# Routed expert feed-forward, rotary attention, and a second routed expert pass

A Trainium2 kernel in raw Bass, and a series of changes to it. Each change is traced through the code, then its result is given.

The kernel runs a routed expert feed-forward over 32 token tiles, then layernorm and 16-head rotary attention per two-tile sequence, then a second routed expert pass that scatters to `out`. Attention is pipelined over 64 head groups: each engine walks the same step numbers `n` in its own instruction stream, and `seq(n, lead)` decides which sequence a stage handles at a step. Bank 7 of `PS` is shared by many Tensor results; `use7` numbers its uses, `filled7` counts writes by the Tensor engine and `emptied7` counts reads by Scalar and Vector. The second routing is done in three lots given by `ROUTE_LOTS`, partly while attention still runs: the chain is layernorm, `inverse_deviation`, logits, `one_hot`, `lot_seen`, `rank` on the Tensor engine, `lot_take` and `lot_place`, after which Pool scatters rows of `XX` to `slots`. Semaphores alone order the engines.

## The inputs

The reference program's inputs, by name, type and shape:

~~~text
L0_attn_x: float32 [16, 256, 128]
L0_attn_wq: float32 [128, 128]
L0_attn_wk: float32 [128, 128]
L0_attn_wv: float32 [128, 128]
L0_attn_wproj: float32 [128, 128]
L0_attn_g_rms: float32 [8]
L0_ffn_Wr: float32 [8, 128]
L0_ffn_br: float32 [8]
L0_ffn_W1: float32 [8, 512, 128]
L0_ffn_b1: float32 [8, 512]
L0_ffn_W2: float32 [8, 128, 512]
L0_ffn_b2: float32 [8, 128]
~~~

## The kernel

This version passes the check below. Parts that the changes do not touch are left out, as marked.

~~~python
import concourse.bass as bass
from concourse import mybir
from contextlib import ExitStack
import numpy as np
P = 128
SEQ_TILES = 2
N_SEQ = 16
N_TILES = N_SEQ * SEQ_TILES
T = SEQ_TILES * P
N_HEAD = 16
HD = P // N_HEAD
N_EXP = 8
D_FF = 512
FC = D_FF // P
EPS = 1e-5
S_TILES = N_TILES + N_EXP - 1
CH = 4
N_CHUNK = N_TILES // CH
GH = 4
N_GRP = N_HEAD // GH
R_XS = 7
R_WS = 3
R_YS = 4
LEAD = 5
SPLIT = 3 * HD
R_QK = 8
R_V = 5
MAX_LEAD = 6
QKT_LEAD = 7
FIRST = -20
N_LOT = 1 + N_CHUNK
ROW = P + 3
CAP = N_TILES * P + P
ROUTE_LOTS = ((0, 22), (22, 28), (28, 32))
NORM_AT = {60: 1}
INVERSE_AT = {51: 0, 61: 1}
LOGITS_AT = {61: 1}
HOT_AT = {53: 0, 61: 1}
SEEN_AT = {54: 0, 61: 1}
RANK_AT = {55: 0, 62: 1}
PLACE_AT = {56: 0, 62: 1}
TABLE_AT = 59
FULL = ROUTE_LOTS[0][1] - N_EXP + 1
TAIL = 64
SENT_LOT = 1
SPARE = N_TILES - ROUTE_LOTS[SENT_LOT][1] + 1
AHEAD = 7
DRAIN_FIRST = {0: (64,), 1: (65,)}
DRAIN_SECOND = {2: (66, 67), 3: (68,)}
LAST = {"norm": 4, "inverse": 5, "logits": 5, "hot": 5, "seen": 6, "rank": 8, "place": 7, "ends": 8, "table": 9}
XN4_LATE = -2
HIGH_AT = {-12: 0, -5: 1}
GATHER_STEP = [-14, -14, -10, -10, -9, -5, -3, -1, -6, -3, -2, 1, 2, 5, 6, 9, 10, 13, 14, 17, 18, 21, 22, 25]
def program(nc, x, wqkvT, wpT, g_rms, wrT, br, w1T, b1, w2T, b2,
            ident, before, ones, expert_rank, tile_start, rope_cos, rope_sin, out):
    F32, F32R, I32, BF16 = mybir.dt.float32, mybir.dt.float32r, mybir.dt.int32, mybir.dt.bfloat16
    ALU, ACT, AX = mybir.AluOpType, mybir.ActivationFunctionType, mybir.AxisListType.X
    ds = bass.ds
    rows = nc.dram_tensor("rows", [N_TILES * P, P + 2], F32).ap()
    slots = nc.dram_tensor("slots", [N_EXP * CAP + P, ROW], F32).ap()
    mid = nc.dram_tensor("mid", [S_TILES * P, P], F32).ap()
# ... lines 62 to 64 left out
    with ctx:
        def sb(name, shape, dt=F32):
            return ctx.enter_context(nc.sbuf_tensor(name, shape, dt))
        def pb(name, shape=(P, 512), dt=F32):
            return ctx.enter_context(nc.psum_tensor(name, list(shape), dt))
        def sem(name):
            return ctx.enter_context(nc.semaphore(name))
        XX = sb("XX", [P, N_TILES, ROW])
        X, Rstd, NegMr, Id = XX[:, :, 0:P], XX[:, :, P], XX[:, :, P + 1], XX[:, :, P + 2].bitcast(I32)
        XN = sb("XN", [P, 2 * SEQ_TILES, P])
# ... lines 75 to 86 left out
        I = sb("I", [P, P])
# ... lines 88 to 153 left out
        XT = Sq[:].rearrange("p u q t d -> p u (q t d)")
# ... lines 155 to 160 left out
        HL = sb("HL", [P, 2, 2, SEQ_TILES, N_HEAD, 4, HD], F32R)
# ... lines 162 to 168 left out
        PS = pb("PS", [P, 8, 512])
# ... lines 170 to 182 left out
        wr_sum = sem("wr_sum")
        unit_ready = sem("unit_ready")
        wr_centred = sem("wr_centred")
        wpT_ps = sem("wpT_ps")
        wpT_ready = sem("wpT_ready")
        wpr_ps = sem("wpr_ps")
        wpr_ready = sem("wpr_ready")
        std_ready = sem("std_ready")
        logit_in = sem("logit_in")
        xr_ready = sem("xr_ready")
        x2_in = [sem(f"x2_in{u}") for u in range(R_XS)]
        sent_out = sem("sent_out")
        sent_ready = sem("sent_ready")
        lot_out = [sem(f"lot_out{i}") for i in range(len(ROUTE_LOTS))]
        lot_ready = sem("lot_ready")
        lg_terms = sem("lg_terms")
        lg_ready = sem("lg_ready")
        offs_ready = sem("offs_ready")
        xnT_ps = sem("xnT_ps")
        xnT_ready = sem("xnT_ready")
        logits_ps = sem("logits_ps")
        totals_ready = sem("totals_ready")
        counts_ps = sem("counts_ps")
        slots_ready = sem("slots_ready")
        at_col = sem("at_col")
        at_tile = sem("at_tile")
        ids_ready = sem("ids_ready")
        tok_ps = sem("tok_ps")
        tok_ready = sem("tok_ready")
        rows_out = [sem(f"rows_out{c}") for c in range(N_CHUNK)]
        b1_ps = sem("b1_ps")
        b1_ready = sem("b1_ready")
# ... lines 215 to 253 left out
        N_ALL = N_SEQ * N_GRP
        N_CONST = 15
        END = N_ALL + 5
        LOT = [None, slice(0, 2), slice(2, CH)] + [slice(CH * c, CH * c + CH) for c in range(1, N_CHUNK)]
        LN = [slice(0, N_TILES)] + LOT[1:] + [slice(a, b) for a, b in ROUTE_LOTS]
        STATS_AT = {(-15, -4, 1)[c - 1] if c < 4 else 8 * c - 26: c + 2 for c in range(1, N_CHUNK)}
        ROOT_AT = {(-14, -3, 2)[c - 1] if c < 4 else 8 * c - 23: c + 2 for c in range(1, N_CHUNK)}
        POOL_LOTS = 6
        EARLY = 8
        GATHER_AT = {}
        for j in range(EARLY, N_TILES):
            GATHER_AT.setdefault(GATHER_STEP[j - EARLY], []).append(j)
        FILL = {-18: 40, -16: 1, -14: 4, -13: 0, -12: 3, -10: 4, -9: 3, -8: 3, -7: 4, -6: 3, -5: 2, -4: 2, -3: 1, -2: 2, -1: 1}
        def lot(j):
            return 1 if j < 2 else 2 + j // CH if j >= CH else 2
        HIGH, LOW = ((0, slice(0, 3, 2)), (1, slice(0, 2))), ((0, 1), (1, 2))
        def group(m):
            return 0 <= m < N_ALL
        def seq(n, lead):
            b, r = divmod(n + lead, N_GRP)
            return b if r == 0 and 0 <= b < N_SEQ else -1
        def score_bank(m, pair):
            return 4 if pair else 0 if m % 2 and group(m + MAX_LEAD) else 2
        def max_bank(m, pair):
            return 2 * ((m + pair) % 2)
# ... lines 279 to 295 left out
        def xt_bank(n):
            return n % 2 if n < S_TILES else 0
        def y_bank(n):
            return 6 + n % 2 if n < S_TILES else 1
        def tile_expert(k, t):
            return (Exp2I if k and t >= FULL else ExpI)[0:1, t:t + 1]
        def count(first, n, u):
            return len([t for t in range(first, n + 1) if t % R_YS == u])
        @block.sync
        def _(sp):
# ... lines 306 to 319 left out
            for g in range(N_GRP):
                for h in range(GH):
                    at = 2 * GH * HD * (g // 2) + 2 * HD * h + HD * (g % 2)
                    sp.dma_start(Wp[at:at + HD, 0:P], wpT[HD * (GH * g + h):HD * (GH * g + h + 1), :]).then_inc(wp_in, 16)
            sp.wait_ge(ln_shift, 1)
            for c in range(N_CHUNK):
                a, b = c * CH, (c + 1) * CH
# ... lines 327 to 332 left out
            for b in range(N_SEQ):
                sp.wait_ge(emptied7, use7["nmaxT", b])
                for g in range(N_GRP):
                    sp.dma_start(QkT[SPLIT:P:32, (N_GRP * b + g) % R_QK, 0, :].bitcast(F32),
# ... lines 337 to 343 left out
            sp.wait_ge(offs_ready, 1)
            sp.wait_ge(lot_out[0], 16 * ROUTE_LOTS[0][1])
            for t in range(AHEAD):
                fetch_tile(t)
            sp.wait_ge(sent_ready, 1)
            for e in range(N_EXP):
                first = sp.value_load(SentI[0:1, e:e + 1], min_val=0, max_val=N_EXP * CAP - SPARE * P)
                sp.dma_start(slots[ds(first, SPARE * P), :].rearrange("(a p) r -> p a r", p=P),
                             Sent[:].unsqueeze(1).to_broadcast([P, SPARE, ROW])).then_inc(sent_out, 16)
            for t in range(AHEAD, FULL):
                fetch_tile(t)
            sp.wait_ge(offs_ready, 2)
            for i in range(1, len(ROUTE_LOTS)):
                sp.wait_ge(lot_out[i], 16 * (ROUTE_LOTS[i][1] - ROUTE_LOTS[i][0]))
            for t in range(FULL, S_TILES):
                fetch_tile(t)
# ... lines 360 to 362 left out
        def _(pool):
            nc.gpsimd.iota(Col[:], [[1, P]], channel_multiplier=0, allow_small_or_imprecise_dtypes=True).then_inc(const_done, 1)
            nc.gpsimd.iota(TileCol[:], [[1, S_TILES]], channel_multiplier=0, allow_small_or_imprecise_dtypes=True).then_inc(const_done, 1)
            nc.gpsimd.iota(FromEnd[:], [[-1, N_TILES]], base=N_TILES, channel_multiplier=0, allow_small_or_imprecise_dtypes=True).then_inc(const_done, 1)
            nc.gpsimd.iota(Row[:], [[0, 1]], channel_multiplier=1, allow_small_or_imprecise_dtypes=True).then_inc(const_done, 1)
            nc.gpsimd.memset(Xs[:], 0.0).then_inc(const_done, 1)
            nc.gpsimd.memset(Smax[:], 0.0).then_inc(const_done, 1)
            nc.gpsimd.memset(HL[:, :, :, :, :, 3, :].rearrange("p u q t h d -> p (u q t h) d").bitcast(F32), 0.0).then_inc(const_done, 1)
            nc.gpsimd.memset(Vg[:], 0.0).then_inc(const_done, 1)
            nc.gpsimd.iota(Region[:], [[CAP, N_EXP]], channel_multiplier=0, allow_small_or_imprecise_dtypes=True).then_inc(const_done, 1)
            nc.gpsimd.iota(Id[:], [[P, N_TILES]], channel_multiplier=1).then_inc(const_done, 1)
            nc.gpsimd.memset(Sent[:], 0.0).then_inc(const_done, 1)
            pool.wait_ge(const_done, 11)
            nc.gpsimd.iota(Sent[:, P + 2:P + 3].bitcast(I32), [[0, 1]], base=N_TILES * P, channel_multiplier=0).then_inc(const_done, 1)
            nc.gpsimd.memset(Vg[:].rearrange("p u t k c -> p (u t k) c")[:, :, 0:GH * 32]
                             .rearrange("p n (h r) -> p n h r", r=32)[:, :, :, HD:HD + 1], 1.0).then_inc(const_done, 1)
            nc.gpsimd.memset(Zero[:], 0.0).then_inc(const_done, 1)
            nc.gpsimd.memset(HL[:, :, 1, :, :, 3, 0:1].rearrange("p u t h d -> p u (t h) d").bitcast(F32), 1.0).then_inc(const_done, 1)
            pool.wait_ge(const_done, N_CONST)
            def gather_all():
# ... lines 383 to 395 left out
            def place(i, j):
                if j == ROUTE_LOTS[i][0]:
                    pool.wait_ge(lot_ready, i + 1)
                    if i == SENT_LOT + 1:
                        pool.wait_ge(sent_out, 16 * (N_EXP + 1))
                pool.indirect_dma_start(
                    slots, bass.IndirectOffsetOnAxis(ap=SlotI[:, j:j + 1], axis=0),
                    XX[:, j, :], None,
                    bounds_check=N_EXP * CAP - 1, oob_is_err=False).then_inc(lot_out[i], 16)
            def scatter(t):
                n = S_TILES + t
                pool.wait_ge(y_ready, n + 1)
                pool.indirect_dma_start(
                    out, bass.IndirectOffsetOnAxis(ap=Xs[:, t % R_XS, P + 2:P + 3].bitcast(I32), axis=0),
                    Ys[:, n % R_YS, :], None,
                    bounds_check=N_TILES * P - 1, oob_is_err=False).then_inc(y_out[n % R_YS], 16)
            def fetch(j):
                pool.indirect_dma_start(
                    X[:, j, :], None, mid,
                    bass.IndirectOffsetOnAxis(ap=SlotI[:, j:j + 1], axis=0),
                    bounds_check=S_TILES * P - 1, oob_is_err=False).then_inc(mid_in[lot(j)], 16)
            def lot_layernorm(i):
                r = LN[i]
                pt, ps = nc.gpsimd.tensor_tensor, nc.gpsimd.tensor_scalar
                done = 3 * (i - POOL_LOTS)
                if i <= N_LOT:
                    pool.wait_ge(lot_stats, i)
                else:
                    pool.wait_ge(stats_done, N_CHUNK + r.stop // SEQ_TILES)
                pt(Dm[:, r], St[:, r, 1], St[:, r, 4], ALU.subtract)
                pt(Mean[:, r], St[:, r, 1], St[:, r, 4], ALU.add)
                pt(Var[:, r], St[:, r, 2], St[:, r, 5], ALU.add).then_inc(lot_terms, 1)
                pool.wait_ge(lot_terms, done + 1)
                pt(Dm[:, r], Dm[:, r], Dm[:, r], ALU.mult).then_inc(lot_terms, 1)
                ps(Mean[:, r], Mean[:, r], 0.5, None, ALU.mult)
                ps(Var[:, r], Var[:, r], 1.0 / P, EPS, ALU.mult, ALU.add)
                pool.wait_ge(lot_terms, done + 2)
                ps(Dm[:, r], Dm[:, r], 0.25, None, ALU.mult).then_inc(lot_terms, 1)
                pool.wait_ge(lot_terms, done + 3)
                pt(Var[:, r], Var[:, r], Dm[:, r], ALU.add).then_inc(ln_var, 1)
            gather_all()
            for u in range(R_YS):
                pool.wait_ge(y_kept[u], 16 * count(0, S_TILES - 1, u))
            for j in range(EARLY):
                fetch(j)
            pool.wait_ge(tables_ready, 1)
            def rope(b, tt):
                u = b % 2
                pool.wait_ge(emptied6, use6[f"qkv{tt}", b])
                if b >= 2:
                    pool.wait_ge(rn_ready, b - 1)
                if b >= 1:
                    pool.wait_ge(rot_ready, SEQ_TILES * (b - 1) + tt + 1)
                heads = QkRaw[:, u, tt, 0:2 * P].rearrange("p (q h d) -> p q h d", q=2, d=HD)
                nc.gpsimd.tensor_tensor(Rot[:, u, :, tt, :].rearrange("p q (h d) -> p q h d", d=HD), heads,
                                        RopeA[:, tt].unsqueeze(2).to_broadcast([P, 2, N_HEAD, HD]), ALU.mult)
                half = HD // 2
                swapped = RotB[:, :, tt, :].rearrange("p q (h d) -> p q h d", d=HD)
                for a, c in ((0, half), (half, 0)):
                    last = nc.gpsimd.tensor_tensor(swapped[:, :, :, a:a + half], heads[:, :, :, c:c + half],
                                                   RopeB[:, tt, :, a:a + half].unsqueeze(2).to_broadcast([P, 2, N_HEAD, half]),
                                                   ALU.mult)
                last.then_inc(rot_terms, 1)
                if tt == 1:
                    j = SEQ_TILES * b
                    pool.wait_ge(std_ready, lot(j))
                    nc.gpsimd.tensor_tensor(Lg[:, j:j + SEQ_TILES, :], QkRaw[:, u, :, 2 * P:2 * P + N_EXP],
                                            Std[:, j:j + SEQ_TILES].unsqueeze(2).to_broadcast([P, SEQ_TILES, N_EXP]),
                                            ALU.mult).then_inc(logit_in, 1)
                pool.wait_ge(rot_terms, 2 * b + tt + 1)
                nc.gpsimd.tensor_tensor(Rot[:, u, :, tt, :], Rot[:, u, :, tt, :], RotB[:, :, tt, :], ALU.add).then_inc(rot_ready, 1)
            def split(b):
                u = b % 2
                pool.wait_ge(rn_ready, b + 1)
                pool.wait_ge(hl_ready, b)
                if b >= 2:
                    pool.wait_ge(filled7, use7["qkT", N_GRP * (b - 2) + N_GRP - 1])
                n = SEQ_TILES * N_HEAD
                if b >= len(HIGH_AT):
# ... lines 475 to 482 left out
                    hl = HL[:, u, qk].rearrange("p t h s d -> p (t h) s d")
                    last = nc.gpsimd.tensor_tensor(hl[:, :, lo, :], Rn[:, u, n * qk:n * qk + n],
                                                   hl[:, :, 0, :].bitcast(F32), ALU.subtract)
                last.then_inc(hl_ready, 1)
            for n in range(FIRST, END):
                if STATS_AT.get(n - 1, 0) >= POOL_LOTS:
                    lot_layernorm(STATS_AT[n - 1])
                if seq(n, 16) >= 0:
                    rope(seq(n, 16), 0)
                if seq(n, 11) > 0:
                    split(seq(n, 11))
                if seq(n, 14) >= 0:
                    rope(seq(n, 14), 1)
                for j in GATHER_AT.get(n, ()):
                    fetch(j)
            lot_layernorm(N_LOT + 1)
            r = slice(*ROUTE_LOTS[0])
            shape = [P, r.stop - r.start, N_EXP]
            pool.wait_ge(ln_rstd, N_LOT + 2)
            nc.gpsimd.tensor_tensor(NegMr[:, r], Mean[:, r], Rstd[:, r], ALU.mult).then_inc(lg_terms, 1)
            pool.wait_ge(emptied7, use7["proj", r.stop // SEQ_TILES - 1])
            nc.gpsimd.tensor_tensor(Lg[:, r], Lg[:, r], Rstd[:, r].unsqueeze(2).to_broadcast(shape), ALU.mult).then_inc(lg_terms, 1)
            pool.wait_ge(lg_terms, 2)
            nc.gpsimd.tensor_scalar(NegMr[:, r], NegMr[:, r], -1.0, None, ALU.mult).then_inc(ln_shift, 1)
            nc.gpsimd.tensor_tensor(Lg[:, r], Lg[:, r], Br[:].unsqueeze(1).to_broadcast(shape), ALU.add).then_inc(lg_ready, 1)
            for i in range(2):
                for j in range(*ROUTE_LOTS[i]):
                    place(i, j)
            last = list(range(*ROUTE_LOTS[2]))
            for t in range(S_TILES):
                if t >= LAST["place"] and last:
                    place(2, last.pop(0))
                scatter(t)
        @block.tensor
        def _(pe):
            def turn_chunk(c, bank):
                for u in range(CH):
                    last = nc.tensor.transpose(PS[:, bank, u * P:(u + 1) * P], X[:, CH * c + u, :], I[:])
                last.then_inc(xnT_ps, 1)
            def logits(c, bank):
# ... lines 523 to 534 left out
            def rank(i):
                pe.wait_ge(emptied7, use7["rank", i] - 1)
                pe.wait_ge(totals_ready, i + 2)
                if i:
# ... lines 539 to 551 left out
            def experts(k):
                K0 = k * S_TILES
                def x_transpose(t):
                    n = K0 + t
                    pe.wait_ge(xr_ready, n + 1)
                    if n >= (1 if k else 2):
                        pe.wait_ge(xsT_ready, n if k else n - 1)
                    nc.tensor.transpose(PS[:, xt_bank(n), 0:P], Xr[:, n % 2, :], I[:]).then_inc(xsT_ps, 1)
                def up(t):
# ... lines 561 to 571 left out
                def down(t):
# ... lines 573 to 576 left out
                    if n >= (1 if k else 2):
                        pe.wait_ge(y_ready, n if k else n - 1)
                    for c in range(FC):
                        last = nc.tensor.matmul(PS[:, y_bank(n), 0:P], HsT[:, n % 2, c, :],
# ... lines 581 to 628 left out
            def project_qkv(b, tt):
                if tt == 0:
                    pe.wait_ge(emptied7, use7["turn", N_GRP * b - 17])
                if use6[f"qkv{tt}", b] > 1:
                    pe.wait_ge(emptied6, use6[f"qkv{tt}", b] - 1)
                nc.tensor.matmul(PS[:, 6, 0:3 * P + N_EXP], XnT[:, b % 2, tt * P:(tt + 1) * P], Wqkv[:],
                                 start=True, stop=True).then_inc(filled6, 1)
            def qk_transpose(m):
# ... lines 637 to 642 left out
                if before7 and before7[0][0] != "qkT":
                    pe.wait_ge(emptied7, use7["qkT", m] - 1)
                for qk in range(2):
                    for tt in range(SEQ_TILES):
# ... lines 647 to 649 left out
            def max_scores(m, pair):
                if pair == 0:
                    pe.wait_ge(emptied7, use7["qkT", m])
                if pair == 0 and m:
                    pe.wait_ge(smax_ready, 2 * m)
                if pair == 1 and group(m - MAX_LEAD):
                    pe.wait_ge(exp_ready, 2 * (m - MAX_LEAD) + 1)
                elif pair == 1 and m:
                    pe.wait_ge(smax_ready, 2 * m - 1)
                for tt in range(SEQ_TILES):
                    for h in (2 * pair, 2 * pair + 1):
                        rows = slice(32 * h, 32 * h + SPLIT)
                        last = nc.tensor.matmul(PS[:, max_bank(m, pair) + h % 2, tt * T:(tt + 1) * T],
                                                QkT[rows, m % R_QK, 0, tt * P:(tt + 1) * P],
                                                QkT[rows, m % R_QK, 1, :], start=True, stop=True)
                last.then_inc(smax_ps, 1)
            def max_transpose(b):
                pe.wait_ge(smax_ready, 2 * N_GRP * (b + 1))
                if not group(N_GRP * b - 2 + MAX_LEAD):
                    pe.wait_ge(emptied7, use7["nmaxT", b] - 1)
                for tt in range(SEQ_TILES):
                    last = nc.tensor.transpose(PS[:, 7, tt * P:(tt + 1) * P], Smax[:, b % 2, tt, :], I[:])
                last.then_inc(filled7, 1)
            def scores(m):
                b, g = divmod(m, N_GRP)
                pe.wait_ge(max_in[m % R_QK], 16 * (m // R_QK + 1))
                pe.wait_ge(smax_ready, min(2 * (m + MAX_LEAD - 1) + 1, 2 * N_ALL))
                if m:
                    pe.wait_ge(exp_ready, 2 * m)
                for c in range(SEQ_TILES):
                    for h in range(GH):
                        rows = slice(32 * h, 32 * h + SPLIT + 1)
                        last = nc.tensor.matmul(PS[:, score_bank(m, h // 2) + h % 2, c * T:(c + 1) * T],
                                                QkT[rows, m % R_QK, 1, c * P:(c + 1) * P],
                                                QkT[rows, m % R_QK, 0, :], start=True, stop=True)
                last.then_inc(score_ps, 1)
# ... lines 686 to 699 left out
            def y_transpose(b):
                pe.wait_ge(emptied6, use6["yu", 2 * b + 1])
                for tt in range(SEQ_TILES):
                    for p in range(2):
                        at = (2 * tt + p) * P
                        last = nc.tensor.transpose(PS[:, 7, at:at + P], YuT[:, (2 * b + p) % N_GRP, tt * P:(tt + 1) * P], I[:])
                last.then_inc(filled7, 1)
            def turn(n):
                b, c = seq(n, -7), seq(n, 17)
                if b >= 0:
                    pe.wait_ge(emptied7, use7["yb", b])
                    for tt in range(SEQ_TILES):
                        last = nc.tensor.transpose(PS[:, 7, tt * P:(tt + 1) * P], Yn[:, tt, :], I[:])
# ... lines 713 to 717 left out
            def project(b):
                pe.wait_ge(emptied7, use7["turn", N_GRP * b + 7])
                if b == 0:
                    pe.wait_ge(wpr_ready, 1)
# ... lines 722 to 725 left out
            def fill(n):
                for _ in range(FILL.get(n, 0)):
                    nc.tensor.matmul(PS[:, 5, :], AtCol[:, 0, :], AtCol[:, 0:4, :].rearrange("p j d -> p (j d)"),
                                     start=True, stop=True)
            pe.wait_ge(wp_in, 16 * N_HEAD)
            pe.wait_ge(xsT_ready, S_TILES)
            nc.tensor.transpose(PS[:, 1, 0:P], Wp[:, 0:P], I[:]).then_inc(wpT_ps, 1)
            pe.wait_ge(wpT_ready, 1)
            nc.tensor.matmul(PS[:, 1, P:P + N_EXP], WpT[:], WrC, start=True, stop=True).then_inc(wpr_ps, 1)
            def step(n):
                fill(n)
                if group(n):
                    scores(n)
                if group(n + MAX_LEAD):
                    max_scores(n + MAX_LEAD, 0)
                if n >= min(RANK_AT):
                    for key in (("yb", seq(n, -5)), ("nmaxT", seq(n, 2)), ("proj", seq(n, -8)), ("turn", n), ("qkT", n + QKT_LEAD)):
                        if key in use7:
                            pe.wait_ge(emptied7, use7[key] - 1)
                            break
                if seq(n, -5) >= 0:
                    y_transpose(seq(n, -5))
                if seq(n, 2) >= 0:
                    max_transpose(seq(n, 2))
                if seq(n, -8) >= 0:
                    project(seq(n, -8))
                if ("turn", n) in use7:
                    turn(n)
                if group(n - 1):
                    values(n - 1)
                if group(n + QKT_LEAD) and not group(n - 1):
                    qk_transpose(n + QKT_LEAD)
                if group(n + MAX_LEAD):
                    max_scores(n + MAX_LEAD, 1)
                if group(n + QKT_LEAD) and group(n - 1):
                    qk_transpose(n + QKT_LEAD)
                if seq(n, 16) >= 0:
                    project_qkv(seq(n, 16), 0)
                if seq(n, 14) >= 0:
                    project_qkv(seq(n, 14), 1)
                if n in RANK_AT:
                    rank(RANK_AT[n])
# ... lines 768 to 771 left out
        def _(act):
            def copy(dst, src):
                return nc.scalar.activation(dst, src, ACT.Copy)
            def inverse_deviation(i):
# ... lines 776 to 778 left out
                act.wait_ge(ln_log, i + 1)
                nc.scalar.activation(Rstd[:, r], LnVar[:, r], ACT.Exp, scale=-0.5).then_inc(ln_rstd, 1)
                if 1 <= i <= N_LOT:
                    nc.scalar.activation(Std[:, r], LnVar[:, r], ACT.Exp, scale=0.5).then_inc(std_ready, 1)
# ... lines 783 to 860 left out
            def yu_copy(j):
                b = j // 2
                act.wait_ge(filled6, use6["yu", j])
                if b >= 2:
                    act.wait_ge(filled7, use7["yb", b - 2])
                copy(YuT[:, j % N_GRP, :], PS[:, 6, 0:T]).then_inc(emptied6, 1)
            def max_copy(b):
# ... lines 868 to 915 left out
            def step(n):
                if group(n):
                    exps(n, 0)
                if seq(n, 2) >= 0:
                    max_copy(seq(n, 2))
                if ("turn", n) in use7:
                    turn_copy(n)
                if group(n):
                    exps(n, 1)
                if group(n - 1) and n % 2 == 0:
                    yu_copy(n // 2 - 1)
                if group(n + QKT_LEAD):
                    qkT_copy(n + QKT_LEAD)
                if n in ROOT_AT:
                    inverse_deviation(ROOT_AT[n])
                if seq(n, 12) >= 0:
                    inverse_root(seq(n, 12))
                if seq(n, 16) >= 0:
                    qkv_copy(seq(n, 16), 0)
                if seq(n, 14) >= 0:
                    qkv_copy(seq(n, 14), 1)
                if n in HIGH_AT:
                    high(HIGH_AT[n])
                if n in INVERSE_AT:
                    inverse_deviation(N_LOT + 1 + INVERSE_AT[n])
# ... lines 941 to 946 left out
        def _(dve):
            def link(ins):
                links[0] += 1
                ins.then_inc(step_done, 1)
                dve.wait_ge(step_done, links[0])
            links = [0]
            tt_, ts_ = nc.vector.tensor_tensor, nc.vector.tensor_scalar
            def stats(r, done):
                for j in range(r.start, r.stop):
                    last = nc.vector.bn_stats(St[:, j, :], X[:, j, :])
                last.then_inc(done, 1)
            def layernorm(i):
                r = LN[i]
                if 1 <= i <= N_LOT:
                    dve.wait_ge(lot_stats, i)
                else:
                    dve.wait_ge(stats_done, N_CHUNK + (r.stop // SEQ_TILES if i else 0))
                tt_(Mean[:, r], St[:, r, 1], St[:, r, 4], ALU.add)
                tt_(Dm[:, r], St[:, r, 1], St[:, r, 4], ALU.subtract)
                link(tt_(Var[:, r], St[:, r, 2], St[:, r, 5], ALU.add))
                ts_(Mean[:, r], Mean[:, r], 0.5, None, ALU.mult)
                link(tt_(Dm[:, r], Dm[:, r], Dm[:, r], ALU.mult))
                link(nc.vector.scalar_tensor_tensor(out=Var[:, r], in0=Dm[:, r], scalar=P / 4.0, in1=Var[:, r],
                                                    op0=ALU.mult, op1=ALU.add))
                ts_(Var[:, r], Var[:, r], 1.0 / P, EPS, ALU.mult, ALU.add).then_inc(ln_var, 1)
            def row_shift(i):
                r = slice(*ROUTE_LOTS[i - 1]) if i else slice(0, N_TILES)
                dve.wait_ge(ln_rstd, N_LOT + 1 + i if i else 1)
                nc.vector.scalar_tensor_tensor(out=NegMr[:, r], in0=Mean[:, r], scalar=-1.0, in1=Rstd[:, r],
                                               op0=ALU.mult, op1=ALU.mult).then_inc(ln_shift, 1)
            def scaled_logits(r, logits):
                shape = [P, r.stop - r.start, N_EXP]
                link(tt_(Lg[:, r], logits, Rstd[:, r].unsqueeze(2).to_broadcast(shape), ALU.mult))
                link(tt_(Lg[:, r], Lg[:, r], Br[:].unsqueeze(1).to_broadcast(shape), ALU.add))
            def one_hot(r):
                shape = [P, r.stop - r.start, N_EXP]
                over_experts = lambda a: a.unsqueeze(2).to_broadcast(shape)
                ranks = Rank[:].unsqueeze(1).to_broadcast(shape)
                link(nc.vector.tensor_reduce(Mx[:, r], Lg[:, r], AX, ALU.max))
                link(tt_(Hot[:, r], Lg[:, r], over_experts(Mx[:, r]), ALU.is_ge))
                link(tt_(Lg[:, r], Hot[:, r], ranks, ALU.mult))
                link(nc.vector.tensor_reduce(Mx[:, r], Lg[:, r], AX, ALU.max))
                link(tt_(Hot[:, r], ranks, over_experts(Mx[:, r]), ALU.is_equal))
# ... lines 990 to 993 left out
            def slot_numbers(r):
                shape = [P, r.stop - r.start, N_EXP]
                link(tt_(Place[:, r], Seen[:, r], Base[:].unsqueeze(1).to_broadcast(shape), ALU.add))
                link(tt_(Place[:, r], Place[:, r], Hot[:, r], ALU.mult))
                link(nc.vector.tensor_reduce(SlotF[:, r], Place[:, r], AX, ALU.add))
                return nc.vector.tensor_copy(SlotI[:, r], SlotF[:, r])
# ... lines 1000 to 1004 left out
            def ends():
                link(nc.vector.tensor_tensor_scan(End[:], OneCol[:, 0:N_EXP], Pad[:], 0.0, ALU.mult, ALU.add))
# ... lines 1007 to 1015 left out
                link(nc.vector.tensor_reduce(OffF[:, a:b], ExpC[:, a:b], AX, ALU.add))
                link(tt_(OffF[:, a:b], OffF[:, a:b], Start[:, 0:b - a], ALU.add))
            def lot_logits(i):
                r = slice(*ROUTE_LOTS[i])
                row_shift(i + 1)
                dve.wait_ge(emptied7, use7["proj", r.stop // SEQ_TILES - 1])
                scaled_logits(r, Lg[:, r])
            def lot_seen(i):
                a, b = ROUTE_LOTS[i]
                link(seen(slice(a, b)))
                if i == 0:
                    run = nc.vector.tensor_copy(Run[:, 0, :], Seen[:, b - 1, :])
                else:
                    run = tt_(Run[:, i, :], Run[:, i - 1, :], Seen[:, b - 1, :], ALU.add)
                run.then_inc(totals_ready, 1)
            def lot_take(i):
                dve.wait_ge(filled7, use7["rank", i])
                if i == SENT_LOT:
                    tt_(SentI[:], PS[:, 7, N_EXP:2 * N_EXP], Region[:], ALU.add).then_inc(sent_ready, 1)
                else:
                    link(nc.vector.tensor_copy(Counts[:], PS[:, 7, N_EXP:2 * N_EXP]))
                nc.vector.scalar_tensor_tensor(out=Base[:], in0=PS[:, 7, 0:N_EXP], scalar=-1.0, in1=Region[:],
                                               op0=ALU.add, op1=ALU.add).then_inc(emptied7, 1)
            def lot_place(i):
                dve.wait_ge(emptied7, use7["rank", i])
                slot_numbers(slice(*ROUTE_LOTS[i])).then_inc(lot_ready, 1)
            def full_table():
                whole_tiles(Counts[:], False)
                ends()
                link(ts_(Gap[:], Pad[:], -1.0, float(CAP), ALU.mult, ALU.add))
                tile_experts(0, FULL, ExpI).then_inc(slots_ready, 1)
                dve.wait_ge(slots_ready, 2)
                tile_offsets(0, FULL)
                nc.vector.tensor_copy(OffI[:, 0:FULL], OffF[:, 0:FULL]).then_inc(offs_ready, 1)
                link(ts_(End[:], End[:], float(FULL * P), None, ALU.min))
                nc.vector.tensor_copy(Done[:, 0:1], End[:, 0:1])
                link(tt_(Done[:, 1:N_EXP], End[:, 1:N_EXP], End[:, 0:N_EXP - 1], ALU.subtract))
            def rest_ends():
                whole_tiles(Counts[:], True)
                link(tt_(Pad[:], Pad[:], Done[:, 0:N_EXP], ALU.subtract))
                ends()
                link(tt_(Gap[:], Done[:, 1:N_EXP + 1], Done[:, 0:N_EXP], ALU.subtract))
                link(tt_(Gap[:], Gap[:], Pad[:], ALU.subtract))
                link(ts_(Gap[:], Gap[:], float(CAP), None, ALU.add))
# ... lines 1060 to 1065 left out
            def route():
                every = slice(0, N_TILES)
                dve.wait_ge(logits_ps, N_CHUNK)
                dve.wait_ge(route_in, 16 * 5)
                scaled_logits(every, PS[:, 2, 0:N_TILES * N_EXP].rearrange("p (j e) -> p j e", e=N_EXP))
# ... lines 1071 to 1085 left out
                tt_(AtTile[:], TileCol[:].unsqueeze(1).to_broadcast(wide),
                    DivF[:].unsqueeze(2).to_broadcast(wide), ALU.is_equal).then_inc(at_tile, 1)
                dve.wait_ge(at_tile, 1)
                tt_(Ids[:, :, 0, :], AtTile[:], FromEnd[:].unsqueeze(2).to_broadcast(wide), ALU.mult).then_inc(ids_ready, 1)
                for a in range(0, N_TILES, N_TILES // 2):
                    b = a + N_TILES // 2
                    wide = [P, N_TILES // 2, P]
                    tt_(AtCol[:, a:b, :], Col[:].unsqueeze(1).to_broadcast(wide),
                        ModF[:, a:b].unsqueeze(2).to_broadcast(wide), ALU.is_equal).then_inc(at_col, 1)
                tile_experts(0, S_TILES, ExpI).then_inc(slots_ready, 1)
                dve.wait_ge(w_in, 16 * 8)
                ts_(B2[:], B2[:], 0.5, None, ALU.mult).then_inc(b2_ready, 1)
                dve.wait_ge(b2_ready, 1)
                dve.wait_ge(b1_ready, 1)
                dve.wait_ge(tok_ps, 1)
                link(nc.vector.tensor_copy(TokLo[:], PS[:, 3, S_TILES:2 * S_TILES]))
                link(nc.vector.scalar_tensor_tensor(out=TokF[:], in0=PS[:, 3, 0:S_TILES], scalar=-float(P), in1=TokLo[:],
                                                    op0=ALU.mult, op1=ALU.add))
                ts_(TokI[:], TokF[:], float(N_TILES * P), None, ALU.add).then_inc(tok_ready, 1)
            def experts(k):
                K0 = k * S_TILES
# ... lines 1107 to 1163 left out
            def reload(i):
                dve.wait_ge(mid_in[i], 16 * (LOT[i].stop - LOT[i].start))
                stats(LOT[i], lot_stats)
# ... lines 1167 to 1196 left out
            def xn(b):
                dve.wait_ge(ln_rstd, lot(SEQ_TILES * b) + 1)
                if b >= 2:
                    dve.wait_ge(filled7, use7["turn", N_GRP * (b - 2) - 17])
                for j in range(SEQ_TILES * b, SEQ_TILES * (b + 1)):
                    last = ts_(XN[:, j % (2 * SEQ_TILES), :], X[:, j, :], Mean[:, j:j + 1], Rstd[:, j:j + 1],
# ... lines 1203 to 1213 left out
            def normalise(b):
                u = b % 2
                dve.wait_ge(rr_ready, b + 1)
                dve.wait_ge(rot_ready, SEQ_TILES * (b + 1))
                if b >= 2:
                    dve.wait_ge(hl_ready, b - 1)
                n = SEQ_TILES * 2 * N_HEAD
                tt_(Rn[:, u], Rot[:, u].rearrange("p q t (h d) -> p (q t h) d", d=HD),
                    Rr[:, u].unsqueeze(2).to_broadcast([P, n, HD]), ALU.mult).then_inc(rn_ready, 1)
            def low(b):
                u, n = b % 2, SEQ_TILES * N_HEAD
# ... lines 1225 to 1229 left out
            def maxima(m, pair):
                b, g = divmod(m, N_GRP)
                dve.wait_ge(smax_ps, 2 * m + pair + 1)
                if b >= 2:
                    dve.wait_ge(filled7, use7["nmaxT", b - 2])
                at = 64 * pair + g
                nc.vector.tensor_reduce(Smax[:, b % 2, :, at:at + 33:32].rearrange("p t h -> p h t"),
                                        PS[:, max_bank(m, pair):max_bank(m, pair) + 2, :].rearrange("p h (t s) -> p h t s", s=T),
                                        AX, ALU.max).then_inc(smax_ready, 1)
            def y_normalise(b):
                dve.wait_ge(filled7, use7["yb", b])
                yb = PS[:, 7, :].rearrange("p (n r) -> p n r", r=32)[:, :, 0:2 * (HD + 1)].rearrange("p n (j r) -> p n j r", j=2)
                nc.vector.reciprocal(Rden[:], yb[:, :, :, HD]).then_inc(rden_ready, 1)
                dve.wait_ge(rden_ready, b + 1)
                if b >= 1:
                    dve.wait_ge(filled7, use7["turn", N_GRP * (b - 1) + 7])
                tt_(Yn[:].rearrange("p t (n j d) -> p (t n) j d", j=2, d=HD), yb[:, :, :, 0:HD],
                    Rden[:].unsqueeze(3).to_broadcast([P, SEQ_TILES * N_HEAD // 2, 2, HD]), ALU.mult)\
                    .then_inc(emptied7, 1)
            def residual(b):
                dve.wait_ge(filled7, use7["proj", b])
                xs = X[:, SEQ_TILES * b:SEQ_TILES * (b + 1), :]
                ps = PS[:, 7, 0:SEQ_TILES * (P + N_EXP)].rearrange("p (t d) -> p t d", d=P + N_EXP)
                lg = Lg[:, SEQ_TILES * b:SEQ_TILES * (b + 1), :]
                dve.wait_ge(logit_in, b + 1)
                tt_(xs, ps[:, :, 0:P], xs, ALU.add)
                tt_(lg, ps[:, :, P:P + N_EXP], lg, ALU.add).then_inc(emptied7, 1)
                dve.wait_ge(emptied7, use7["proj", b])
                stats(slice(SEQ_TILES * b, SEQ_TILES * b + SEQ_TILES), stats_done)
            def step(n):
                if RANK_AT.get(n - 1) == 0:
                    lot_take(0)
                if group(n + MAX_LEAD):
                    maxima(n + MAX_LEAD, 0)
                if seq(n, -5) >= 0:
                    y_normalise(seq(n, -5))
                if seq(n, -8) >= 0:
                    residual(seq(n, -8))
                if group(n + MAX_LEAD):
                    maxima(n + MAX_LEAD, 1)
                if seq(n, 20) >= 0 and n != XN4_LATE - 2:
                    xn(seq(n, 20))
                if n == XN4_LATE:
                    xn(4)
                if n == FIRST:
                    reload(2)
                    layernorm(2)
                if n in STATS_AT:
                    reload(STATS_AT[n])
                    if STATS_AT[n] < POOL_LOTS:
                        layernorm(STATS_AT[n])
                if seq(n, 13) >= 0:
                    sums(seq(n, 13))
                if seq(n, 11) >= 0 and n != -7:
                    normalise(seq(n, 11))
                if n == -11:
                    low(0)
                if n == -6:
                    normalise(1)
                if n in PLACE_AT:
                    if PLACE_AT[n]:
                        lot_take(PLACE_AT[n])
                    lot_place(PLACE_AT[n])
                if n in NORM_AT:
                    layernorm(N_LOT + 1 + NORM_AT[n])
                if n in LOGITS_AT:
                    lot_logits(LOGITS_AT[n])
                if n in HOT_AT:
                    if HOT_AT[n] == 0:
                        dve.wait_ge(lg_ready, 1)
                    one_hot(slice(*ROUTE_LOTS[HOT_AT[n]]))
                if n in SEEN_AT:
                    lot_seen(SEEN_AT[n])
                if n == TABLE_AT:
                    full_table()
            def last_lot(t):
                i = len(ROUTE_LOTS) - 1
                if t == LAST["norm"]:
                    layernorm(N_LOT + 1 + i)
                if t == LAST["logits"]:
                    lot_logits(i)
                if t == LAST["hot"]:
                    one_hot(slice(*ROUTE_LOTS[i]))
                if t == LAST["seen"]:
                    lot_seen(i)
                if t == LAST["place"]:
                    lot_take(i)
                    lot_place(i)
                if t == LAST["ends"]:
                    rest_ends()
                if t == LAST["table"]:
                    rest_table()
            for n in range(FIRST, TAIL):
                step(n)
            link(nc.vector.memset(Done[:, N_EXP:N_EXP + 1], 0.0))
            experts(1)
def kernel(**inputs):
    import concourse.bacc as bacc
    from concourse.bass_utils import run_bass_kernel_spmd
    def lay(a):
        return np.ascontiguousarray(a)
    a = {n.replace("L0_attn_", "").replace("L0_ffn_", ""): np.asarray(v) for n, v in inputs.items()}
    inv_freq = (1.0 / np.float32(10000.0) ** (np.arange(0, HD, 2, dtype=np.float32) / np.float32(HD))).astype(np.float32)
    freqs = np.outer(np.arange(T, dtype=np.float32), inv_freq).astype(np.float32)
    def bf16(v):
        import ml_dtypes
        return v.astype(ml_dtypes.bfloat16).astype(np.float32).reshape(SEQ_TILES, P, HD // 2).transpose(1, 0, 2)
    cos, sin = bf16(np.cos(freqs)), bf16(np.sin(freqs))
    row = np.arange(P)
    arrays = {
# ... lines 1340 to 1352 left out
        "expert_rank": np.tile(N_EXP - np.arange(N_EXP, dtype=np.float32), (P, 1)),
# ... lines 1354 to 1358 left out
    args = [nc.dram_tensor(n, v.shape, mybir.dt.from_np(v.dtype), kind="ExternalInput").ap() for n, v in arrays.items()]
    out = nc.dram_tensor("out", (N_TILES * P, P), mybir.dt.float32, kind="ExternalOutput").ap()
# ... lines 1361 to 1364 left out
~~~

## The check

Each version is built for the chip and then run in the instruction-level simulator with its race detector on. The run must end, and the outputs must be finite and agree with the reference within bounds. A version can fail by a data race (a PSUM bank conflict among them), a semaphore race, a deadlock, NaN or inf, wrong values, a read of memory that it has not written, or a refusal by the build. The simulator fills memory that was never written with NaN and refuses most reads of bytes that still belong to an earlier tile.

## Change 1, to the kernel above

~~~diff
--- before.py
+++ after.py
@@ -33,12 +33,12 @@
 CAP = N_TILES * P + P
 ROUTE_LOTS = ((0, 22), (22, 28), (28, 32))
 NORM_AT = {60: 1}
-INVERSE_AT = {51: 0, 61: 1}
+INVERSE_AT = {50: 0, 61: 1}
 LOGITS_AT = {61: 1}
-HOT_AT = {53: 0, 61: 1}
-SEEN_AT = {54: 0, 61: 1}
-RANK_AT = {55: 0, 62: 1}
-PLACE_AT = {56: 0, 62: 1}
+HOT_AT = {52: 0, 61: 1}
+SEEN_AT = {53: 0, 61: 1}
+RANK_AT = {54: 0, 62: 1}
+PLACE_AT = {55: 0, 62: 1}
 TABLE_AT = 59
 FULL = ROUTE_LOTS[0][1] - N_EXP + 1
 TAIL = 64
~~~

The change moves the Scalar-engine inverse, the one-hot, the seen counts, the rank and the placement of the first routing lot one step earlier each. Two things are to be checked: whether each write to bank 7 of `PS` after `rank(0)` waits until `lot_take(0)` has read the bank, and whether Pool can signal `lg_ready` without needing anything Vector does after its wait at step 52.

`rank(0)` is the last call of Tensor step 54, and `if n >= min(RANK_AT)` now holds from 54 on. At step 55 `seq(n, -5)`, `seq(n, 2)` and `seq(n, -8)` are all -1, so the first key found is `("turn", 55)`. Its wait is for `use7["turn", 55] - 1`, which is `use7["rank", 0]`. That count needs the `emptied7` increment on the `Base` write in `lot_take(0)`, the first call of Vector step 55. All later bank 7 writes stand behind this wait in the Tensor stream. `lot_take(0)` needs only `rank(0)`, fed by `lot_seen(0)` at Vector step 53, so no circle forms.

Pool's last loop work is `split(15)` at n = 49, which needs `normalise(15)` of Vector step 49. `lot_layernorm(N_LOT + 1)` then waits for `stats_done` 8 + 11 = 19, and the `Lg` product for `use7["proj", 10]`; `residual(10)` at Vector step 48 supplies both. `ln_rstd` comes from Scalar step 50, where `scores(50)` needs `maxima(55, 0)` of Vector step 49. Everything behind `lg_ready` precedes the wait at step 52.

Verdict: it passes the check.

Result: the version passed the check.

## Change 2, to the kernel above

~~~diff
--- before.py
+++ after.py
@@ -1295,8 +1295,6 @@
                 if n in LOGITS_AT:
                     lot_logits(LOGITS_AT[n])
                 if n in HOT_AT:
-                    if HOT_AT[n] == 0:
-                        dve.wait_ge(lg_ready, 1)
                     one_hot(slice(*ROUTE_LOTS[HOT_AT[n]]))
                 if n in SEEN_AT:
                     lot_seen(SEEN_AT[n])
@@ -1313,7 +1311,6 @@
                 if t == LAST["seen"]:
                     lot_seen(i)
                 if t == LAST["place"]:
-                    lot_take(i)
                     lot_place(i)
                 if t == LAST["ends"]:
                     rest_ends()
~~~

The change removes the Vector engine's wait on `lg_ready` before the first lot's `one_hot`, and the `lot_take(i)` call before `lot_place(i)` in `last_lot`. Two things are to be checked: whether Pool's writes to `Lg` for the first lot are ordered before `one_hot` reads them, and whether `emptied7` reaches `use7["rank", 2]` with `Base` holding the last lot's values when `lot_place` runs.

At Vector step 53 `one_hot` starts with `nc.vector.tensor_reduce(Mx[:, r], Lg[:, r], AX, ALU.max)` on tiles 0 to 21. After its loop Pool writes the same tiles of `Lg` twice: a product with `Rstd`, then a sum with `Br` that carries `.then_inc(lg_ready, 1)`. The product itself waits for `ln_rstd`, raised at Scalar step 51.

With `dve.wait_ge(lg_ready, 1)` deleted, the Vector calls at steps 51 to 53 are `maxima`, `residual(11)` and `y_normalise(12)`. They wait on `smax_ps`, `filled7`, `logit_in`, `emptied7` and `rden_ready`. The only one of these that Pool raises is `logit_in`, inside `rope`, long before the sum. Pool and Vector are separate streams, so the reduce can read `Lg` before or during Pool's write: a data race.

The second place is faulty too. `lot_place(2)` waits for `emptied7` at `use7["rank", 2]`, yet the increment for that use sits in `lot_take(2)`, which is no longer called. The count stays one short, and `Base` keeps the previous lot's values. That stop lies in `last_lot` at t = 7, after step 53, so the race is met first.

Verdict: it fails with a data race.

Result: the version failed with a data race.

~~~text
RaceCondition: Single-core race (core 0)
READ(Lg) without proper synchronization with prior op WRITE(Lg) which is Pool instruction #337, but this READ is only synchronized with Pool instructions through #333.
Prior Instruction I-1704 :  PL TensorTensor out=[dt.float32@Lg_set:[[256, 128], [1, 176]]] in=[dt.float32@Lg_set:[[256, 128], [1, 176]], dt.float32@Br_set:[[8, 128], [0, 22], [1, 8]]] op=AluOpType.add  update:S[lg_ready]++1
Current Instruction I-14129 : DVE TensorReduce out=[dt.float32@Mx_set:[[32, 128], [1, 22]]] in=[dt.float32@Lg_set:[[256, 128], [8, 22], [1, 8]]] op=AluOpType.max axis=AxisListType.X  update:S[step_done]++1
~~~

## Change 3, to the kernel above

~~~diff
--- before.py
+++ after.py
@@ -31,14 +31,14 @@
 N_LOT = 1 + N_CHUNK
 ROW = P + 3
 CAP = N_TILES * P + P
-ROUTE_LOTS = ((0, 22), (22, 28), (28, 32))
+ROUTE_LOTS = ((0, 24), (24, 28), (28, 32))
 NORM_AT = {60: 1}
-INVERSE_AT = {51: 0, 61: 1}
+INVERSE_AT = {53: 0, 61: 1}
 LOGITS_AT = {61: 1}
-HOT_AT = {53: 0, 61: 1}
-SEEN_AT = {54: 0, 61: 1}
-RANK_AT = {55: 0, 62: 1}
-PLACE_AT = {56: 0, 62: 1}
+HOT_AT = {55: 0, 61: 1}
+SEEN_AT = {56: 0, 61: 1}
+RANK_AT = {57: 0, 62: 1}
+PLACE_AT = {58: 0, 62: 1}
 TABLE_AT = 59
 FULL = ROUTE_LOTS[0][1] - N_EXP + 1
 TAIL = 64
@@ -738,11 +738,10 @@
                     scores(n)
                 if group(n + MAX_LEAD):
                     max_scores(n + MAX_LEAD, 0)
-                if n >= min(RANK_AT):
-                    for key in (("yb", seq(n, -5)), ("nmaxT", seq(n, 2)), ("proj", seq(n, -8)), ("turn", n), ("qkT", n + QKT_LEAD)):
-                        if key in use7:
+                else:
+                    for key in (("yb", seq(n, -5)), ("proj", seq(n, -8)), ("turn", n)):
+                        if use7.get(key, 0) > 1:
                             pe.wait_ge(emptied7, use7[key] - 1)
-                            break
                 if seq(n, -5) >= 0:
                     y_transpose(seq(n, -5))
                 if seq(n, 2) >= 0:
@@ -1028,7 +1027,7 @@
                 else:
                     run = tt_(Run[:, i, :], Run[:, i - 1, :], Seen[:, b - 1, :], ALU.add)
                 run.then_inc(totals_ready, 1)
-            def lot_take(i):
+            def lot_place(i):
                 dve.wait_ge(filled7, use7["rank", i])
                 if i == SENT_LOT:
                     tt_(SentI[:], PS[:, 7, N_EXP:2 * N_EXP], Region[:], ALU.add).then_inc(sent_ready, 1)
@@ -1036,7 +1035,6 @@
                     link(nc.vector.tensor_copy(Counts[:], PS[:, 7, N_EXP:2 * N_EXP]))
                 nc.vector.scalar_tensor_tensor(out=Base[:], in0=PS[:, 7, 0:N_EXP], scalar=-1.0, in1=Region[:],
                                                op0=ALU.add, op1=ALU.add).then_inc(emptied7, 1)
-            def lot_place(i):
                 dve.wait_ge(emptied7, use7["rank", i])
                 slot_numbers(slice(*ROUTE_LOTS[i])).then_inc(lot_ready, 1)
             def full_table():
@@ -1257,8 +1255,6 @@
                 dve.wait_ge(emptied7, use7["proj", b])
                 stats(slice(SEQ_TILES * b, SEQ_TILES * b + SEQ_TILES), stats_done)
             def step(n):
-                if RANK_AT.get(n - 1) == 0:
-                    lot_take(0)
                 if group(n + MAX_LEAD):
                     maxima(n + MAX_LEAD, 0)
                 if seq(n, -5) >= 0:
@@ -1287,8 +1283,6 @@
                 if n == -6:
                     normalise(1)
                 if n in PLACE_AT:
-                    if PLACE_AT[n]:
-                        lot_take(PLACE_AT[n])
                     lot_place(PLACE_AT[n])
                 if n in NORM_AT:
                     layernorm(N_LOT + 1 + NORM_AT[n])
@@ -1313,7 +1307,6 @@
                 if t == LAST["seen"]:
                     lot_seen(i)
                 if t == LAST["place"]:
-                    lot_take(i)
                     lot_place(i)
                 if t == LAST["ends"]:
                     rest_ends()
~~~

The change grows the first lot to 24 tiles, shifts its steps, merges `lot_take` into `lot_place`, and keeps the Tensor engine's extra `emptied7` waits only where `group(n + MAX_LEAD)` is false. Two things are to be checked: whether every bank 7 write after `rank(0)` waits for `lot_place` to read its result, and whether the `emptied7` counts awaited in the earliest steps are reachable there.

The `else` belongs to `if group(n + MAX_LEAD)`, which is false from n = 58 on, since 58 + 6 = 64. `rank(0)` ends Tensor step 57. The next bank 7 write is `max_transpose(15)` at step 58; `group(64)` is false, so its own line waits for `use7["nmaxT", b] - 1`, equal to `use7["rank", 0]`. That increment is the one in `lot_place(0)`, at Vector step 58, after the reads into `Counts` and `Base`. Steps 59, 60, 61 and 63 find `turn`, `proj` or `yb` in the `else` loop and wait for the preceding use, so `turn(63)` waits for `lot_place(1)`'s read as well. `rank(0)` is fed by `lot_seen(0)` at Vector step 56, ahead of `lot_place(0)`, so no circle forms.

Below step -6 the keys found are `turn` at -17, -13 and -9, the first three uses. `use7.get(key, 0) > 1` skips the first. The other two ask for counts 1 and 2, which `project_qkv(0, 0)` at step -16 and `project_qkv(1, 0)` at -12 already awaited through `use7["turn", N_GRP * b - 17]`. Both are reachable.

Verdict: it passes the check.

Result: the version passed the check.

## Change 4, on top of change 3

~~~diff
--- before.py
+++ after.py
@@ -32,13 +32,13 @@
 ROW = P + 3
 CAP = N_TILES * P + P
 ROUTE_LOTS = ((0, 24), (24, 28), (28, 32))
-NORM_AT = {60: 1}
-INVERSE_AT = {53: 0, 61: 1}
-LOGITS_AT = {61: 1}
-HOT_AT = {55: 0, 61: 1}
-SEEN_AT = {56: 0, 61: 1}
+NORM_AT = {53: 0, 60: 1}
+INVERSE_AT = {54: 0, 61: 1}
+LOGITS_AT = {55: 0, 62: 1}
+HOT_AT = {56: 0, 62: 1}
+SEEN_AT = {57: 0, 62: 1}
 RANK_AT = {57: 0, 62: 1}
-PLACE_AT = {58: 0, 62: 1}
+PLACE_AT = {58: 0, 63: 1}
 TABLE_AT = 59
 FULL = ROUTE_LOTS[0][1] - N_EXP + 1
 TAIL = 64
@@ -418,10 +418,7 @@
                 r = LN[i]
                 pt, ps = nc.gpsimd.tensor_tensor, nc.gpsimd.tensor_scalar
                 done = 3 * (i - POOL_LOTS)
-                if i <= N_LOT:
-                    pool.wait_ge(lot_stats, i)
-                else:
-                    pool.wait_ge(stats_done, N_CHUNK + r.stop // SEQ_TILES)
+                pool.wait_ge(lot_stats, i)
                 pt(Dm[:, r], St[:, r, 1], St[:, r, 4], ALU.subtract)
                 pt(Mean[:, r], St[:, r, 1], St[:, r, 4], ALU.add)
                 pt(Var[:, r], St[:, r, 2], St[:, r, 5], ALU.add).then_inc(lot_terms, 1)
@@ -495,16 +492,6 @@
                     rope(seq(n, 14), 1)
                 for j in GATHER_AT.get(n, ()):
                     fetch(j)
-            lot_layernorm(N_LOT + 1)
-            r = slice(*ROUTE_LOTS[0])
-            shape = [P, r.stop - r.start, N_EXP]
-            pool.wait_ge(ln_rstd, N_LOT + 2)
-            nc.gpsimd.tensor_tensor(NegMr[:, r], Mean[:, r], Rstd[:, r], ALU.mult).then_inc(lg_terms, 1)
-            pool.wait_ge(emptied7, use7["proj", r.stop // SEQ_TILES - 1])
-            nc.gpsimd.tensor_tensor(Lg[:, r], Lg[:, r], Rstd[:, r].unsqueeze(2).to_broadcast(shape), ALU.mult).then_inc(lg_terms, 1)
-            pool.wait_ge(lg_terms, 2)
-            nc.gpsimd.tensor_scalar(NegMr[:, r], NegMr[:, r], -1.0, None, ALU.mult).then_inc(ln_shift, 1)
-            nc.gpsimd.tensor_tensor(Lg[:, r], Lg[:, r], Br[:].unsqueeze(1).to_broadcast(shape), ALU.add).then_inc(lg_ready, 1)
             for i in range(2):
                 for j in range(*ROUTE_LOTS[i]):
                     place(i, j)
@@ -1289,8 +1276,6 @@
                 if n in LOGITS_AT:
                     lot_logits(LOGITS_AT[n])
                 if n in HOT_AT:
-                    if HOT_AT[n] == 0:
-                        dve.wait_ge(lg_ready, 1)
                     one_hot(slice(*ROUTE_LOTS[HOT_AT[n]]))
                 if n in SEEN_AT:
                     lot_seen(SEEN_AT[n])
~~~

The change moves the first lot's layernorm, row shift and logits from Pool to the Vector engine and shifts several routing steps. Two things are to be checked: whether Pool's `place` reads `Rstd` and `NegMr` only after `inverse_deviation` and `row_shift` have written them, and whether `lot_seen` and `rank`, now sharing a step for each of the first two lots, proceed without a circular wait on `totals_ready` or `emptied7`.

`place(0, 0)` sends `XX[:, j, :]`, which holds `Rstd` and `NegMr`, after `pool.wait_ge(lot_ready, i + 1)`. `Rstd` is written at Scalar step 54. `row_shift(1)`, in `lot_logits(0)` at Vector step 55, waits for `ln_rstd` at `N_LOT + 2` = 11 and then writes `NegMr`. `lot_ready` rises on the last instruction of `lot_place(0)` at Vector step 58, with more than ten `link` operations between. The Trainium skill (VectorE: DVE Perf Modes) reports that one intervening Vector operation or a semaphore ends the staleness that the next Vector operation can see in an earlier result. Both columns are therefore written before Pool sends them.

At step 57 Vector runs `maxima(63, 0)`, `y_normalise(13)` and `maxima(63, 1)` before `lot_seen(0)`. These need Tensor work that stands before `rank(0)` in that step. `rank(0)` needs `emptied7` from `y_normalise(13)` and `totals_ready` 2 from `lot_seen(0)`; its reader `lot_place(0)` follows at step 58.

At step 62 `rank(1)` needs `y_normalise(14)` of step 61 and `lot_seen(1)`. `lot_logits(1)` there waits for Scalar step 61 and `residual(13)` of step 60. `lot_place(1)` at 63 frees `turn(63)`, and no circle closes.

Verdict: it passes the check.

Result: the version passed the check.

## Change 5, on top of change 1

~~~diff
--- before.py
+++ after.py
@@ -31,14 +31,14 @@
 N_LOT = 1 + N_CHUNK
 ROW = P + 3
 CAP = N_TILES * P + P
-ROUTE_LOTS = ((0, 22), (22, 28), (28, 32))
-NORM_AT = {60: 1}
-INVERSE_AT = {50: 0, 61: 1}
-LOGITS_AT = {61: 1}
-HOT_AT = {52: 0, 61: 1}
-SEEN_AT = {53: 0, 61: 1}
-RANK_AT = {54: 0, 62: 1}
-PLACE_AT = {55: 0, 62: 1}
+ROUTE_LOTS = ((0, 24), (24, 28), (28, 32))
+NORM_AT = {53: 0, 60: 1}
+INVERSE_AT = {54: 0, 61: 1}
+LOGITS_AT = {55: 0, 62: 1}
+HOT_AT = {56: 0, 62: 1}
+SEEN_AT = {57: 0, 62: 1}
+RANK_AT = {57: 0, 62: 1}
+PLACE_AT = {58: 0, 63: 1}
 TABLE_AT = 59
 FULL = ROUTE_LOTS[0][1] - N_EXP + 1
 TAIL = 64
~~~

The change grows the first routing lot to 24 tiles, adds it to `NORM_AT` and `LOGITS_AT`, and moves several routing steps, leaving Pool's code as it was. Two things are to be checked: whether `Mean`, `Var`, `NegMr` and `Lg` of that lot are each computed once, by ordered writers, and whether the counts of `ln_var` and `ln_shift` still match what their waiters expect.

After its loop Pool still calls `lot_layernorm(N_LOT + 1)`, whose `LN[10]` is now tiles 0 to 23. The new `NORM_AT` entry makes Vector step 53 call `layernorm(N_LOT + 1 + NORM_AT[n])`, also index 10. Both wait for `stats_done` at 8 + 12 = 20, given by `residual(11)` at Vector step 52, and both then write `Mean`, `Dm` and `Var` of those tiles. Pool adds into `Mean` and halves it with `ps(Mean[:, r], Mean[:, r], 0.5, None, ALU.mult)`; Vector does the same.

Pool signals this work through `lot_terms` and `ln_var`. Vector waits on neither before step 53: the latest Pool signals it has awaited, `rot_ready` and `hl_ready` in `normalise(15)` at step 49 and `logit_in` in `residual(11)`, are all raised inside Pool's loop. Vector's write of `Mean` and Pool's are unordered, a data race.

The count of `ln_var` no longer fits either: it and `ln_shift` each receive two increments for one lot, though the only wait on `ln_shift` is for 1. `lot_logits(0)` at step 55 also rewrites `NegMr` and scales `Lg` a second time. Those faults come after the first instruction of `layernorm` at step 53, so `Mean` is met first.

Verdict: it fails with a data race.

Result: the version failed with a data race.

~~~text
RaceCondition: Single-core race (core 0)
WRITE(Mean) without proper synchronization with prior op WRITE(Mean) which is Pool instruction #330, but this WRITE is only synchronized with Pool instructions through #321.
Prior Instruction I-1692 :  PL TensorScalarPtr out=[dt.float32@Mean_set:[[32, 128], [1, 24]]] in=[dt.float32@Mean_set:[[32, 128], [1, 24]], 0.5] op0=AluOpType.mult reverse0=False op1=AluOpType.bypass reverse1=False apply_transpose=False is_tensor_scalar_addr=False is_scalar_tensor_tensor=False is_tensor_tensor_scan=False negate_second_output=False 
Current Instruction I-14128 : DVE TensorTensor wait:S[stats_done]>=20 out=[dt.float32@Mean_set:[[32, 128], [1, 24]]] in=[dt.float32@St_set+1:[[192, 128], [6, 24]], dt.float32@St_set+4:[[192, 128], [6, 24]]] op=AluOpType.add 
~~~
